# A change to a kernel

A Trainium2 kernel in raw Bass. Each change is traced through the code before it is run; then its result is given, and at the end why.

## The reference

~~~python
import numpy as np
import jax
import jax.numpy as jnp
def _softmax(x, axis=-1):
    return jax.nn.softmax(x, axis=axis)
def _gelu(x):
    return jax.nn.gelu(x, approximate=True)
def _silu(x):
    return jax.nn.silu(x)
def _sigmoid(x):
    return jax.nn.sigmoid(x)
def _layernorm(x, axis=-1, eps=1e-05):
    m = jnp.mean(x, axis=axis, keepdims=True)
    v = jnp.var(x, axis=axis, keepdims=True)
    return (x - m) / jnp.sqrt(v + eps)
def _scatter_add(tgt, idx, src, axis=0):
    return tgt.at[idx].add(src)
def _segment_sum(src, seg, n):
    return jax.ops.segment_sum(src, seg, n)
kernel_name = 'mk_cond_seq_d1_seqx_r4_0f0baf'
def setup_inputs(seed: int=0):
    np.random.seed(seed)
    _w = jnp.asarray
    def _rec_inputs():
        import jax
        import jax.numpy as jnp
        _rk = jax.random.key(seed)
        x = -0.0003482 + 1 * jax.random.normal(jax.random.fold_in(_rk, 1), (2, 1024, 288), jnp.float32)
        _lenS = 1024 - jax.random.randint(jax.random.fold_in(_rk, 7), (2,), 0, max(1, 1024 // 4) + 1, jnp.int32)
        _lenS2 = 1024 - jax.random.randint(jax.random.fold_in(_rk, 8), (2,), 0, max(1, 1024 // 4) + 1, jnp.int32)
        cond_1152 = -0.00342701 + 1.00097 * jax.random.normal(jax.random.fold_in(_rk, 11), (2, 288), jnp.float32)
        return (x, cond_1152)
    x, cond_1152 = _rec_inputs()
    def _L0_cond_setup():
        import jax, jax.numpy as jnp
        import numpy as np
        B, T, D, H = (64, 64, 288, 16)
        HD = D // H
        EPS = 1e-06
        def _ln(x):
            mu = jnp.mean(x, axis=-1, keepdims=True)
            var = jnp.var(x, axis=-1, keepdims=True)
            return (x - mu) * jax.lax.rsqrt(var + EPS)
        def _modulate(x, shift, scale):
            return x * (1.0 + scale[:, None, :]) + shift[:, None, :]
        def _attn(x, Wq, Wk, Wv, Wp, bp):
            b, t, d = x.shape
            q = (x @ Wq).reshape(b, t, H, HD).transpose(0, 2, 1, 3)
            k = (x @ Wk).reshape(b, t, H, HD).transpose(0, 2, 1, 3)
            v = (x @ Wv).reshape(b, t, H, HD).transpose(0, 2, 1, 3)
            scores = jnp.einsum('bhqd,bhkd->bhqk', q, k) / np.sqrt(HD)
            mask = jnp.triu(jnp.ones((t, t), bool), k=1)
            scores = jnp.where(mask, -jnp.inf, scores)
            w = jax.nn.softmax(scores, axis=-1)
            ctx = jnp.einsum('bhqk,bhkd->bhqd', w, v).transpose(0, 2, 1, 3).reshape(b, t, d)
            return ctx @ Wp + bp
        def _mlp(x, W1, b1, W2, b2):
            return jax.nn.silu(x @ W1 + b1) @ W2 + b2
        key = jax.random.key(seed)
        ks = jax.random.split(key, 12)
        s = lambda fan_in: 1.0 / np.sqrt(fan_in)
        return {'x': jax.random.normal(ks[0], (B, T, D), jnp.float32), 'c': jax.random.normal(ks[1], (B, D), jnp.float32), 'Wq': jax.random.normal(ks[2], (D, D), jnp.float32) * s(D), 'Wk': jax.random.normal(ks[3], (D, D), jnp.float32) * s(D), 'Wv': jax.random.normal(ks[4], (D, D), jnp.float32) * s(D), 'Wp': jax.random.normal(ks[5], (D, D), jnp.float32) * s(D), 'bp': jnp.zeros((D,), jnp.float32), 'W1': jax.random.normal(ks[6], (D, 4 * D), jnp.float32) * s(D), 'b1': jnp.zeros((4 * D,), jnp.float32), 'W2': jax.random.normal(ks[7], (4 * D, D), jnp.float32) * s(4 * D), 'b2': jnp.zeros((D,), jnp.float32), 'Wa': jax.random.normal(ks[8], (D, 6 * D), jnp.float32) * s(D), 'ba': jnp.zeros((6 * D,), jnp.float32)}
    _L0_cond_all = _L0_cond_setup()
    _L0_cond_in = {k: v for k, v in _L0_cond_all.items() if k in ('Wq', 'Wk', 'Wv', 'Wp', 'bp', 'W1', 'b1', 'W2', 'b2', 'Wa', 'ba')}
    del _L0_cond_all
    return {'x': x, 'cond_1152': cond_1152, 'L0_cond_Wq': _L0_cond_in['Wq'], 'L0_cond_Wk': _L0_cond_in['Wk'], 'L0_cond_Wv': _L0_cond_in['Wv'], 'L0_cond_Wp': _L0_cond_in['Wp'], 'L0_cond_bp': _L0_cond_in['bp'], 'L0_cond_W1': _L0_cond_in['W1'], 'L0_cond_b1': _L0_cond_in['b1'], 'L0_cond_W2': _L0_cond_in['W2'], 'L0_cond_b2': _L0_cond_in['b2'], 'L0_cond_Wa': _L0_cond_in['Wa'], 'L0_cond_ba': _L0_cond_in['ba']}
def reference(x, cond_1152, L0_cond_Wq, L0_cond_Wk, L0_cond_Wv, L0_cond_Wp, L0_cond_bp, L0_cond_W1, L0_cond_b1, L0_cond_W2, L0_cond_b2, L0_cond_Wa, L0_cond_ba):
    import jax
    import jax.numpy as jnp
    def _L0_cond_ref(x, c, Wq, Wk, Wv, Wp, bp, W1, b1, W2, b2, Wa, ba):
        import jax, jax.numpy as jnp
        import numpy as np
        B, T, D, H = (64, 64, 288, 16)
        HD = D // H
        EPS = 1e-06
        def _ln(x):
            mu = jnp.mean(x, axis=-1, keepdims=True)
            var = jnp.var(x, axis=-1, keepdims=True)
            return (x - mu) * jax.lax.rsqrt(var + EPS)
        def _modulate(x, shift, scale):
            return x * (1.0 + scale[:, None, :]) + shift[:, None, :]
        def _attn(x, Wq, Wk, Wv, Wp, bp):
            b, t, d = x.shape
            q = (x @ Wq).reshape(b, t, H, HD).transpose(0, 2, 1, 3)
            k = (x @ Wk).reshape(b, t, H, HD).transpose(0, 2, 1, 3)
            v = (x @ Wv).reshape(b, t, H, HD).transpose(0, 2, 1, 3)
            scores = jnp.einsum('bhqd,bhkd->bhqk', q, k) / np.sqrt(HD)
            mask = jnp.triu(jnp.ones((t, t), bool), k=1)
            scores = jnp.where(mask, -jnp.inf, scores)
            w = jax.nn.softmax(scores, axis=-1)
            ctx = jnp.einsum('bhqk,bhkd->bhqd', w, v).transpose(0, 2, 1, 3).reshape(b, t, d)
            return ctx @ Wp + bp
        def _mlp(x, W1, b1, W2, b2):
            return jax.nn.silu(x @ W1 + b1) @ W2 + b2
        mod = jax.nn.silu(c) @ Wa + ba
        sh_msa, sc_msa, g_msa, sh_mlp, sc_mlp, g_mlp = jnp.split(mod, 6, axis=1)
        x = x + g_msa[:, None, :] * _attn(_modulate(_ln(x), sh_msa, sc_msa), Wq, Wk, Wv, Wp, bp)
        x = x + g_mlp[:, None, :] * _mlp(_modulate(_ln(x), sh_mlp, sc_mlp), W1, b1, W2, b2)
        return x
    x = _L0_cond_ref(x, cond_1152, L0_cond_Wq, L0_cond_Wk, L0_cond_Wv, L0_cond_Wp, L0_cond_bp, L0_cond_W1, L0_cond_b1, L0_cond_W2, L0_cond_b2, L0_cond_Wa, L0_cond_ba)
    return x
_drawn_inputs = setup_inputs
def setup_inputs(seed=0):
    import zlib
    import numpy as np
    out = dict(_drawn_inputs(seed))
    spreads = {'L0_cond_bp': (0.0, 0.1),
     'L0_cond_b1': (0.0, 0.1),
     'L0_cond_b2': (0.0, 0.1),
     'L0_cond_ba': (0.0, 0.1)}
    factors = {}
    for name, (base, spread) in spreads.items():
        noise = np.random.default_rng([zlib.crc32(name.encode()), seed]).standard_normal(out[name].shape)
        drawn = base * np.exp(spread * noise) if base else spread * noise
        out[name] = jnp.asarray(drawn.astype(out[name].dtype))
    for name, factor in factors.items():
        out[name] = (out[name] * factor).astype(out[name].dtype)
    return out
~~~

## The kernel

This version passes the check below. Parts that the changes do not touch are left out, as marked.

~~~python
import numpy as np
import concourse.bass as bass
from concourse import mybir
def conditioned_transformer_block(nc, x, cond, Wq, Wk, Wv, Wp, bp, W1, b1, W2, b2, Wa, ba, out):
    f32, f32r, bf16, f16 = mybir.dt.float32, mybir.dt.float32r, mybir.dt.bfloat16, mybir.dt.float16
    ALU, ACT, AX = mybir.AluOpType, mybir.ActivationFunctionType, mybir.AxisListType
    B, L, D = x.shape
    P = nc.NUM_PARTITIONS
    H = 16
    HD = D // H
    F = W1.shape[1]
    EPS = 1e-6
    SCALE = 1.0 / float(np.sqrt(HD))
    NEG = -1e30
    TILES = B * L // P
    TQ = L // P
    CHUNK = 512
    CT = CHUNK // P
    FULL = D // P
    REM = D - FULL * P
    XC = D + 2 * REM
    RR = 3 * REM
    RB = RR + 2
    MF = F // P
# ... lines 25 to 28 left out
    HEADS = B * H
    SR = 3 * HD
    SM = SR + 2
    VP = HD + 1
    KC = 96
    NK = D // KC
    GROUPS = [[0], [1, 7], [2, 6], [3, 5], [4]]
    GW = [sum(L - P * kt for kt in g) for g in GROUPS]
    GOFF = [sum(GW[:g]) for g in range(len(GROUPS))]
    NG = len(GROUPS)
    PCOLS = sum(GW)
    KOFF = {}
    for g, kts in enumerate(GROUPS):
        at = GOFF[g]
        for kt in kts:
# ... lines 44 to 58 stand in the diff
        size = int(np.prod(shape[1:])) * (2 if dt in (bf16, f16) else 4)
        where = cursor[0] if at is None else at[0]
        t = nc.alloc_sbuf_tensor_at(name, shape, dt, offset=where)
        (cursor if at is None else at)[0] = where + (size + 31 & ~31)
        return t
# ... lines 64 to 66 left out
    gate = place("gate", [P, B, 2, D], f32)
# ... lines 68 to 78 left out
    ident = place("ident", [P, P], f32)
# ... lines 80 to 85 left out
    res = place("res", [P, 2, D], f32)
# ... lines 87 to 93 left out
    wa_sb = place("wa_sb", [P, NK, 6 * D], f32, a1)
    c_t = place("c_t", [P, NK, B], f32, a1)
    sc_t = place("sc_t", [P, NK, B], f32, a1)
    sc_b = place("sc_b", [P, NK, B, P], f32, a1)
    a2 = [area]
    q_st = place("q_st", [P, 2, L], f32r, a2)
    k_st = place("k_st", [P, 2, L], f32r, a2)
    mneg = place("mneg", [P, 3, P], f32, a2)
# ... lines 102 to 108 left out
    w1_h = place("w1_h", [P, FULL, F], f32r, a3)
    w1_r = place("w1_r", [P, F], f32r, a3)
    w2_r = place("w2_r", [P, D], f32r, a3)
# ... lines 112 to 116 left out
    w2_h = place("w2_h", [P, MF, D], f32r, a3)
    w2_l = place("w2_l", [P, MF, D], f32r, a3)
    v_at = max(a1[0], a2[0], a3[0])
# ... lines 120 to 125 stand in the diff
    raw2b = place("raw2b", [P, D], f32, ar)
    hs = place("hs", [P, 3, CHUNK], f32, ar)
    V_HEADS_1 = -(-3 * F * 4 // (TQ * 3 * VP * 2))
    V_HEADS_2 = -(-(3 * F + MF * D + D) * 4 // (TQ * 3 * VP * 2))
    assert V_HEADS_2 <= HEADS - 3
    assert max(av[0], ar[0]) <= nc.sbuf_usable_end, (av[0], ar[0], nc.sbuf_usable_end)
    from contextlib import ExitStack
    with ExitStack() as ctx:
        ps = ctx.enter_context(nc.psum_tensor("ps", [P, 8, 512], f32))
# ... lines 135 to 141 stand in the diff
            "pool_made", "consts_made", "silu_c", "cond_rows", "mod_mm", "mod_ready", "gate_mm", "gate_ready"))
        bias_split, mod2_mm = sem("bias_split"), sem("mod2_mm")
        wqkv_hi, wqkv_split, wp_hi, wp_split, w1_hi, w1_split, w2_hi, w2_split = (sem(n) for n in (
            "wqkv_hi", "wqkv_split", "wp_hi", "wp_split", "w1_hi", "w1_split", "w2_hi", "w2_split"))
        ln_step, std_ready, mod_copied, xn_ready, t_ready, y_ready, xh_ready, xl_ready, xt_used = (sem(n) for n in (
            "ln_step", "std_ready", "mod_copied", "xn_ready", "t_ready", "y_ready", "xh_ready", "xl_ready", "xt_used"))
        qk_ready, qk_hi, qk_evac, v_ready, v_hi, v_evac, v_mid, v_split = (sem(n) for n in (
# ... lines 149 to 152 left out
        ones_ready, max_ready, max_used, mt_ready, mt_hi, mt_used, st_ready, exp_done = (sem(n) for n in (
            "ones_ready", "max_ready", "max_used", "mt_ready", "mt_hi", "mt_used", "st_ready", "exp_done"))
        lo_vector, lo_pool, pv_ready, pv_used, rden_ready, ctx_ready = (sem(n) for n in (
# ... lines 156 to 165 left out
        slot2 = ps[:, 0:2, :].rearrange("p a c -> p (a c)")
        slot1 = ps[:, 2, :]
        st_slot = [ps[:, 3:5, :].rearrange("p a c -> p (a c)"), ps[:, 5:7, :].rearrange("p a c -> p (a c)")]
# ... lines 169 to 176 stand in the diff
            cols = slice(GOFF[g], GOFF[g] + GW[g])
            w = pt[r][:, cols]
# ... lines 179 to 183 left out
        def stack(tensor, r):
            return tensor[64 * (r % 2):64 * (r % 2) + SM, r // 2, :]
        def load_weight(eng, dst, src, signal):
            n = src.shape[1]
            eng.dma_start(dst[:, 0:FULL, 0:n], src[0:FULL * P, :].rearrange("(k p) n -> p k n", p=P)).then_inc(signal, 16)
            for i in range(3):
                eng.dma_start(dst[i * REM:(i + 1) * REM, FULL, 0:n], src[FULL * P:D, :]).then_inc(signal, 16)
        def load_bias(eng, dst, src, signal):
            for i in range(2):
# ... lines 193 to 201 stand in the diff
            for c in range(TQ // CT):
                load_tokens(c)
            for i, w in enumerate((Wq, Wk, Wv)):
                load_weight(sp, raw[:, :, i * D:(i + 1) * D], w, wqkv_in)
# ... lines 206 to 216 left out
            def load_stacks(n, r):
                q, k = stack(q_st, r).bitcast(f32), stack(k_st, r).bitcast(f32)
                for part, (qe, ke) in enumerate(((0, 0), (1, 0), (0, 1))):
                    to = slice(part * HD, (part + 1) * HD)
                    sp.dma_start(q[to, :], qk_dram[qe, 0, bass.ds(n * HD, HD), :]).then_inc(stacks_in[r], 16)
                    sp.dma_start(k[to, :], qk_dram[ke, 1, bass.ds(n * HD, HD), :]).then_inc(stacks_in[r], 16)
            def maximum_rows(n, r):
                sp.wait_ge(mt_used, n + 1)
                for e in range(2):
                    sp.dma_start(stack(q_st, r)[SR + e:SR + e + 1, :].bitcast(f32),
# ... lines 227 to 234 stand in the diff
                    maximum_rows(n - 1, (r - 1) % 3)
                if not isinstance(n, int) or 2 <= n and n + 1 < HEADS:
                    sp.wait_ge(st_ready, count(NG * (n - 1)))
                    load_stacks(n + 1, (r + 1) % 3)
# ... lines 239 to 259 left out
        def _(pool):
# ... lines 261 to 272 left out
            then_made(nc.gpsimd.affine_select(out=mask_t[:], in_=mask_t[:], compare_op=ALU.is_ge, fill=NEG,
# ... lines 274 to 279 stand in the diff
                for k in range(FULL):
# ... lines 281 to 285 left out
            def lo_of_transposed(cc, ci, par):
                for k in range(3):
                    pool.wait_ge(xh_ready, 3 * cc + k + 1)
                    if k < FULL:
                        nc.gpsimd.tensor_tensor(xl[:, par, k, :], y[:, par, k, :], xh[:, par, k, :].bitcast(f32),
                                                ALU.subtract).then_inc(xl_ready, 1)
                    else:
                        rows = slice(2 * REM, RR)
                        pool.wait_ge(xl_ready, 3 * ci + k + XL_CREDIT)
                        nc.gpsimd.tensor_tensor(xr[rows, par, :], y[rows, par, k, :], xr[rows, par, :].bitcast(f32),
                                                ALU.subtract).then_inc(xl_ready, 1)
                pool.wait_ge(xl_ready, 3 * (ci + 1) + XL_CREDIT)
# ... lines 298 to 300 left out
            def pool_first(j, last):
                for par in range(2):
# ... lines 303 to 313 stand in the diff
                pool_first(j, False)
            pool_first(B - 1, True)
            def pool_lo(n, r, g):
                pool.wait_ge(exp_done, NG * n + g + 1)
                lo_part(nc.gpsimd, n, r, g).then_inc(lo_pool, 1)
# ... lines 319 to 325 stand in the diff
                    pool.wait_ge(rden_ready, m + 1)
# ... lines 327 to 353 stand in the diff
                    for m in range(MF):
# ... lines 355 to 367 left out
        def _(act):
# ... lines 369 to 373 left out
            def round_weight(loaded, value, hi_done, dst_h, dst_r, src, n, rows):
                act.wait_ge(loaded, value)
                nc.scalar.activation(dst_h[:, :, :], src[:, 0:FULL, 0:n], ACT.Copy).then_inc(hi_done, 1)
                nc.scalar.activation(dst_r[0:rows, :], src[0:rows, FULL, 0:n], ACT.Copy).then_inc(hi_done, 1)
            def standard_deviation(g, j):
                act.wait_ge(ln_step, LN_STEPS * g + LN_STEPS - 1)
                rows = bass.ds(TQ * j, TQ)
                nc.scalar.activation(lnv[:, 4, rows], lnv[:, 3, rows], ACT.Sqrt).then_inc(std_ready, 1)
            def hi_of_transposed(cc, par, from_psum=False):
                act.wait_ge(xt_used, cc - 2 + 1 + XT_CREDIT)
                for k in range(3):
                    if from_psum:
                        act.wait_ge(t_ready, 3 * cc + k + 1)
                    else:
                        act.wait_ge(y_ready, 3 * cc + k + 1 + Y_CREDIT)
# ... lines 389 to 397 stand in the diff
                    c = 2 * j + par
                    for m, rows in enumerate(QKP):
# ... lines 400 to 416 stand in the diff
                m = n - 1
                act.wait_ge(pv_ready, count(m - 2))
                for g in range(NG):
                    act.wait_ge(st_ready, NG * m + g + 1)
# ... lines 421 to 428 left out
            def context_rows(j, par):
                for t in range(CT):
                    row = ctx_sb[:, CT * par + t, bass.ds(j, 1), :]
# ... lines 432 to 451 stand in the diff
                for par in range(2):
                    c = 2 * j + par
                    for m in range(MF):
                        act.wait_ge(w1_ready, MF * c + m + 1)
                        act.wait_ge(hl_ready, MF * c + m - 3 + 1 + HS_CREDIT)
                        nc.scalar.activation(hs[:, m % 3, :], ps[:, 3 + m % 3, :], ACT.Silu).then_inc(h_ready, 1)
# ... lines 458 to 465 left out
        def _(dve):
            for signal, credit in ((y_ready, Y_CREDIT), (xl_ready, XL_CREDIT), (xt_used, XT_CREDIT), (v_evac, V_CREDIT),
                                   (v_split, VS_CREDIT), (res1_ready, WP_CREDIT), (x2_ready, RES_CREDIT),
                                   (x3_ready, RES_CREDIT), (h_ready, H_CREDIT), (hl_ready, HS_CREDIT), (res2_ready, W2_CREDIT)):
                dve.sem_inc(signal, credit)
# ... lines 471 to 476 stand in the diff
            last.then_inc(v_split, 1)
            def tile_statistics(g, j, ready):
                for t in range(TQ):
                    ready(t)
                    nc.vector.bn_stats(stats[:, bass.ds(TQ * j + t, 1), :].rearrange("p a c -> p (a c)"),
                                       x_sb[:, bass.ds(TQ * j + t, 1), :].rearrange("p a c -> p (a c)")).then_inc(ln_step, 1)
# ... lines 483 to 496 left out
            def inverse_deviations(g, j):
                dve.wait_ge(std_ready, g + 1)
                rows = bass.ds(TQ * j, TQ)
                nc.vector.reciprocal(lnv[:, 5, rows], lnv[:, 4, rows]).then_inc(ln_step, 1)
                dve.wait_ge(ln_step, LN_STEPS * (g + 1))
            def normalized_rows(j, par):
                for t in range(CT):
                    tile = TQ * j + CT * par + t
                    mean, rstd = lnv[:, 0, bass.ds(tile, 1)], lnv[:, 5, bass.ds(tile, 1)]
                    nc.vector.tensor_scalar(xn[:, par, t:t + 1, 0:D], x_sb[:, bass.ds(tile, 1), :], mean, rstd,
                                            ALU.subtract, ALU.mult).then_inc(xn_ready, 1)
                    nc.vector.tensor_scalar(xn[:, par, t, D:XC].rearrange("p (e c) -> p e c", e=2),
                                            x_sb[:, bass.ds(tile, 1), FULL * P:D].to_broadcast([P, 2, REM]), mean, rstd,
                                            ALU.subtract, ALU.mult).then_inc(xn_ready, 1)
            def transposed(cc, ci, par, kind):
                for k in range(3):
                    rows = slice(0, P) if k < FULL else slice(0, RR)
                    dve.wait_ge(t_ready, 3 * cc + k + 1)
                    dve.wait_ge(xl_ready, 3 * (ci - 2) + k + 1 + XL_CREDIT)
                    nc.vector.tensor_scalar(y[rows, par, k, :], ps[rows, k, :], mod_now[rows, k, kind + 1:kind + 2],
                                            mod_now[rows, k, kind:kind + 1], ALU.mult, ALU.add).then_inc(y_ready, 1)
            def modulation_of(j, kind, value):
                for rows, ks in ((slice(0, P), slice(0, FULL)), (slice(0, RR), slice(FULL, 3))):
                    nc.vector.tensor_copy(mod_now[rows, ks, kind:kind + 2],
                                          modv[rows, bass.ds(j, 1), ks, kind:kind + 2].rearrange("p a k g -> p (a k) g")).then_inc(mod_copied, 1)
                dve.wait_ge(mod_copied, value)
            def bias_rows(hi_done, dst_r, src):
# ... lines 524 to 531 stand in the diff
                        nc.vector.tensor_scalar(modv[rows, b, ks, first + 1], mod_ps[rows, ks, first + 1, b], 1.0, None,
                                                ALU.add).then_inc(signal, 1)
# ... lines 534 to 537 left out
            for k in range(NK):
# ... lines 539 to 550 stand in the diff
                    c = 2 * j + par
                    if par == 0 and not last:
                        for tokens_in in x_in[TQ // CT:]:
# ... lines 554 to 556 left out
                    for m, rows in enumerate(QKP):
# ... lines 558 to 567 stand in the diff
                        dve.wait_ge(v_hi, CT * c + t + 1)
                        dve.wait_ge(v_split, CT * c + t - 2 + 1 + VS_CREDIT + 1)
                        nc.vector.tensor_tensor(v_res[:, t % 2, :].rearrange("p (h d) -> p h d", h=H),
                                                ps[:, 3 + t, 0:D].rearrange("p (h d) -> p h d", h=H), v_part(j, par, t)(0),
                                                ALU.subtract).then_inc(v_evac, 1)
# ... lines 573 to 576 left out
            dve_first(B - 1, True)
# ... lines 578 to 584 stand in the diff
                dve.wait_ge(mt_ready, n + 1)
                nc.vector.tensor_copy(m_t[0:TQ, r, 0, :], slot1[0:TQ, 0:P]).then_inc(mt_hi, 1)
# ... lines 587 to 589 left out
            def vector_lo(n, r, g):
                dve.wait_ge(exp_done, NG * n + g + 1)
# ... lines 592 to 599 left out
            def dve_head(n, r):
                fixed = isinstance(n, int)
                for s, i in enumerate(ORDER):
                    if s == 0 and (not fixed or 1 <= n <= HEADS):
                        split_maximum(n - 1, (r - 1) % 3)
                    if not fixed or n < HEADS:
                        dve.wait_ge(max_ready, TQ * n + s + 1)
                        src = (slot2 if s % 2 == 0 else slot1)[:, 0:(i + 1) * P]
                        nc.vector.tensor_reduce(mneg[:, r, i:i + 1], src, axis=AX.X, op=ALU.max, negate=True).then_inc(max_used, 1)
                    if s in LO_VECTOR_AT and (not fixed or 2 <= n <= HEADS + 1):
                        vector_lo(n - 2, (r - 2) % 3, LO_VECTOR_AT[s])
                    if s == SUMS_AT and (not fixed or 3 <= n <= HEADS + 2):
                        sums(n - 3, r)
# ... lines 613 to 623 stand in the diff
            def context_lo(cc, par):
                for k in range(3):
                    dve.wait_ge(xh_ready, 3 * cc + k + 1)
                    if k < FULL:
                        nc.vector.tensor_tensor(xl[:, par, k, :], ps[:, k, :], xh[:, par, k, :].bitcast(f32),
                                                ALU.subtract).then_inc(y_ready, 1)
                    else:
                        rows = slice(2 * REM, RR)
                        nc.vector.tensor_tensor(xr[rows, par, :], ps[rows, k, :], xr[rows, par, :].bitcast(f32),
# ... lines 633 to 666 stand in the diff
                    if par == 0 and not last:
                        tile_statistics(B + j + 1, j + 1, lambda t: dve.wait_ge(x2_ready, TQ * (j + 1) + t + 1 + RES_CREDIT))
# ... lines 669 to 689 left out
            dve_mlp(B - 1, True)
# ... lines 691 to 699 stand in the diff
                            for kk in range(NK):
                                rows = KC + 1 if kk == 0 else KC
                                last = mm(ps[p0:p0 + cols, bank, at:at + B],
                                          wa_sb[0:rows, kk, group * D + k * P:group * D + k * P + cols],
                                          sc_t[0:rows, kk, :], start=kk == 0, stop=kk == NK - 1)
                return last
            def gate_products(b, i):
# ... lines 707 to 719 stand in the diff
                    cols = slice(k * P, (k + 1) * P) if k < FULL else slice(FULL * P, XC)
                    rows = P if k < FULL else RR
                    pe.wait_ge(y_ready, 3 * (cc - 1) + k + 1 + Y_CREDIT)
                    for t in range(CT):
                        last = nc.tensor.transpose(ps[0:rows, k, t * P:(t + 1) * P], xn[:, par, t, cols], ident[:])
                    last.then_inc(t_ready, 1)
# ... lines 726 to 742 left out
            def pe_first(j, last):
                for par in range(2):
                    c = 2 * j + par
                    pe.wait_ge(xl_ready, 3 * (c + 1) + XL_CREDIT)
                    for m, rows in enumerate(QKP):
                        if m < CT:
                            pe.wait_ge(v_evac, CT * (c - 1) + m + 1 + V_CREDIT)
# ... lines 750 to 757 stand in the diff
                    pe.wait_ge(v_ready, CT * (c + 1))
                    pe.sem_inc(xt_used, 1)
            with pe.Fori(0, B - 1) as j:
                pe_first(j, False)
# ... lines 762 to 770 stand in the diff
                if fixed and n == WARM_AT:
                    warm = v_sb[:, 0, :, :].rearrange("p k c -> p (k c)")
                    for _ in range(8):
                        mm(ps[:, 7, 0:TQ * 3 * VP], ident_b[:], warm, start=True, stop=True)
# ... lines 775 to 780 stand in the diff
                        pe.wait_ge(max_used, count(TQ * n + s - 1))
                        if s == 1:
                            pe.wait_ge(mt_used, n)
                        slot = slot2 if s % 2 == 0 else slot1
                        for c0 in range(0, (i + 1) * P, CHUNK):
# ... lines 786 to 808 stand in the diff
                if g == 0:
                    pe.wait_ge(m_rows[r], 2 * 16 * (k3 + 1))
                pe.wait_ge(exp_done, count(NG * n + g - 1))
# ... lines 812 to 821 left out
            def weighted_values(n, r, i):
# ... lines 823 to 834 left out
                if i == TQ - 1:
                    last.then_inc(pv_ready, 1)
            for n in range(FIRST):
                pe_head(n, n % 3, n // 3, n)
            with pe.Fori(0, (HEADS - FIRST) // LOOPED) as j:
                for i in range(LOOPED):
# ... lines 841 to 850 stand in the diff
                    c = 2 * j + par
                    pe.wait_ge(y_ready, 3 * (2 * B + c + 1) + Y_CREDIT)
                    for t in range(CT):
                        pe.wait_ge(res1_ready, CT * (c - 1) + t + 1 + WP_CREDIT)
                        tokens_first(ps[:, 3 + t, 0:D], wp_h, wp_l, wp_r, slice(0, D), par, t, RB).then_inc(wp_ready, 1)
# ... lines 856 to 907 left out
~~~

## The check

Each version is built for the chip and then run in the instruction-level simulator with its race detector on. The run must end, and the outputs must be finite and agree with the reference within bounds. A version can fail by a data race, a semaphore race, a deadlock, NaN or inf, wrong values, a read of memory that it has not written, or a refusal by the build. The simulator fills memory that was never written with NaN and refuses most reads of bytes that still belong to an earlier tile.

## Change 1, to the kernel above

~~~diff
--- before.py
+++ after.py
@@ -44,15 +44,17 @@
             KOFF[kt] = at
             at += L - P * kt
     ORDER = [7, 3, 6, 2, 5, 1, 4, 0]
-    VALUES_AT = [[0, 1, 2, 3, 4], [5, 6], [7], [], [], [], [], []]
-    SCORES_T_AT = {2: 0, 3: 1, 4: 2, 5: 3, 6: 4}
-    LO_VECTOR_AT, SUMS_AT = {1: 1, 3: 4}, 4
+    VALUES_AT = [[2, 3, 4], [5], [6, 7], [], [], [], [], []]
+    EARLY_VALUES = [0, 1]
+    SCORES_T_AT = [[], [], [0], [1], [2], [3], [4], []]
+    LO_VECTOR_AT, SUMS_AT = {1: 1}, 4
     WARM_AT = 3
+    NEXT_AT = 2
     LN_STEPS = TQ + 8
     LOOPED = 6
     FIRST = HEADS % LOOPED + LOOPED
     GROUP_OF = {kt: g for g, kts in enumerate(GROUPS) for kt in kts}
-    VECTOR_LOS, POOL_LOS = [1, 4], [0, 2, 3]
+    VECTOR_LOS, POOL_LOS = [1], [0, 2, 3, 4]
     qk_dram = nc.dram_tensor("qk_scratch", [2, 2, B * D, L], f32).ap()
     cursor = [nc.sbuf_base + 63 & ~63]
     def place(name, shape, dt, at=None):
@@ -120,6 +122,7 @@
     av = [v_at]
     v_sb = place("v_sb", [P, HEADS, TQ, 3 * VP], bf16, av)
     v_res = place("v_res", [P, 2, D], f32, av)
+    ones = place("ones", [P, P], f32r, av)
     ar = [v_at]
     raw1 = place("raw1", [P, 3, F], f32, ar)
     raw2 = place("raw2", [P, MF, D], f32, ar)
@@ -135,7 +138,7 @@
         def sem(name):
             return ctx.enter_context(nc.semaphore(name))
         x_in = [sem(f"x_in{c}") for c in range(B * L // CHUNK)]
-        wa_rest_in = sem("wa_rest_in")
+        wa_rest_in, ones_in, mod2_ready = sem("wa_rest_in"), sem("ones_in"), sem("mod2_ready")
         cond_in, wa_in, wqkv_in, wp_in, w1_in, w2_in = (sem(n) for n in (
             "cond_in", "wa_in", "wqkv_in", "wp_in", "w1_in", "w2_in"))
         pool_made, consts_made, silu_c, cond_rows, mod_mm, mod_ready, gate_mm, gate_ready = (sem(n) for n in (
@@ -169,8 +172,8 @@
         pv = ps[:, 7, 0:TQ * 3 * VP].rearrange("p (i c) -> p i c", i=TQ)
         Y_CREDIT, XL_CREDIT, XT_CREDIT, V_CREDIT, VS_CREDIT = 3, 6, 2, CT, 2
         WP_CREDIT, RES_CREDIT, H_CREDIT, HS_CREDIT, W2_CREDIT = CT, 2, 3, 3, 2
-        MOD_BANK = 7
-        mod_ps = ps[:, MOD_BANK, 0:12 * B].rearrange("p (k g b) -> p k g b", k=3, g=4)
+        MOD_BANK, MOD2_BANK = 7, 3
+        GATE_BANKS = [0, 1, 2, 7]
         def v_part(j, par, t):
             return lambda i: v_sb[:, bass.ds(H * j, H), CT * par + t, i * VP:i * VP + HD]
         def lo_part(engine, n, r, g):
@@ -193,9 +196,6 @@
                 eng.dma_start(dst[i:i + 1, :], src.rearrange("(a n) -> a n", a=1)).then_inc(signal, 16)
         @block.sync
         def _(sp):
-            for k in range(NK):
-                with nc.allow_non_contiguous_dma(reason="the conditioning vector, a few hundred numbers"):
-                    sp.dma_start(c_t[0:KC, k, :], cond[:, k * KC:(k + 1) * KC].rearrange("b p -> p b")).then_inc(cond_in, 16)
             def load_tokens(c):
                 sp.dma_start(x_sb[:, c * CT:(c + 1) * CT, :],
                              x_tok[c * CHUNK:(c + 1) * CHUNK, :].rearrange("(t p) d -> p t d", p=P)).then_inc(x_in[c], 16)
@@ -227,8 +227,12 @@
                                  m_t[0:TQ, r, e, :].bitcast(f32)).then_inc(m_rows[r], 16)
             for m in range(5):
                 sp.wait_ge(qk_out[m], 16 * len(QK_RUNS[m]) * (B * L // CHUNK))
+            sp.wait_ge(v_ready, TILES)
+            load_stacks(0, 0)
             sp.wait_ge(ones_ready, 1)
-            load_stacks(0, 0)
+            for r in range(3):
+                sp.dma_start(stack(k_st, r)[SR:SM, :].bitcast(f32).rearrange("e (i c) -> e i c", i=TQ),
+                             ones[0:2, :].bitcast(f32).unsqueeze(1).to_broadcast([2, TQ, P])).then_inc(ones_in, 16)
             load_stacks(1, 1)
             def sp_head(n, r):
                 if not isinstance(n, int) or 1 <= n <= HEADS:
@@ -274,6 +278,9 @@
                                               base=0, pattern=[[1, P]], channel_multiplier=-1))
             pool.wait_ge(pool_made, 6)
             nc.gpsimd.tensor_copy(ident_b[:], ident[:]).then_inc(consts_made, 1)
+            for k in range(NK):
+                with nc.allow_non_contiguous_dma(reason="the conditioning vector, a few hundred numbers"):
+                    pool.dma_start(c_t[0:KC, k, :], cond[:, k * KC:(k + 1) * KC].rearrange("b p -> p b")).then_inc(cond_in, 16)
             pool.dma_start(wa_sb[0:KC, :, 2 * D:], Wa[:, 2 * D:].rearrange("(k p) n -> p k n", p=KC)).then_inc(wa_rest_in, 16)
             def split_weight(hi_done, split, dst_h, dst_l, dst_r, src, n):
                 pool.wait_ge(hi_done, 2)
@@ -303,11 +310,8 @@
                     if par == 0 or not last:
                         lo_of_transposed(2 * j + par + 1, 2 * j + par + 1, 1 - par)
                     for t in range(CT):
-                        n = CT * (2 * j + par) + t
                         dst = v_part(j, par, t)
-                        pool.wait_ge(v_evac, n + 1 + V_CREDIT)
-                        nc.gpsimd.tensor_copy(dst(1), v_res[:, t % 2, :].rearrange("p (h d) -> p h d", h=H)).then_inc(v_mid, 1)
-                        pool.wait_ge(v_mid, n + 1)
+                        pool.wait_ge(v_mid, CT * (2 * j + par) + t + 1)
                         nc.gpsimd.tensor_tensor(dst(2), v_res[:, t % 2, :].rearrange("p (h d) -> p h d", h=H), dst(1),
                                                 ALU.subtract).then_inc(v_split, 1)
             with pool.Fori(0, B - 1) as j:
@@ -319,7 +323,9 @@
             def pool_head(n, r):
                 if not isinstance(n, int) or 2 <= n <= HEADS + 1:
                     pool_lo(n - 2, (r - 2) % 3, 3)
-                if not isinstance(n, int) or 1 <= n <= HEADS:
+                if not isinstance(n, int) or 2 <= n <= HEADS + 1:
+                    pool_lo(n - 2, (r - 2) % 3, 4)
+                if not isinstance(n, int) or 1 <= n <= HEADS + 0:
                     pool_lo(n - 1, (r - 1) % 3, 0)
                 if not isinstance(n, int) or 3 <= n <= HEADS + 2:
                     m = n - 3
@@ -327,27 +333,28 @@
                     nc.gpsimd.tensor_tensor(
                         ctx_sb[:, :, :, :].rearrange("p i b d -> p i (b d)")[:, :, bass.ds(m * HD, HD)],
                         csum[:, r, :, 0:HD], rden[:, r, :].unsqueeze(2).to_broadcast([P, TQ, HD]), ALU.mult).then_inc(ctx_ready, 1)
-                if not isinstance(n, int) or 1 <= n <= HEADS:
+                if not isinstance(n, int) or 1 <= n <= HEADS + 0:
                     pool_lo(n - 1, (r - 1) % 3, 2)
             for n in range(FIRST):
                 pool_head(n, n % 3)
             with pool.Fori(0, (HEADS - FIRST) // LOOPED) as j:
                 for i in range(LOOPED):
                     pool_head(LOOPED * j + FIRST + i, (FIRST + i) % 3)
-            for n in range(HEADS, HEADS + 3):
+            for n in range(HEADS, HEADS + 2):
                 pool_head(n, n % 3)
             pool.wait_ge(w1_hi, 2)
             pool.wait_ge(pv_ready, HEADS - 1)
             for k in range(FULL):
                 nc.gpsimd.tensor_tensor(w1_l[:, k, :], raw1[:, k, :], w1_h[:, k, :].bitcast(f32), ALU.subtract).then_inc(w1_split, 1)
+            pool_head(HEADS + 2, (HEADS + 2) % 3)
             with pool.Fori(0, B) as j:
                 for t in range(TQ):
                     pool.wait_ge(res1_ready, TQ * j + t + 1 + WP_CREDIT)
                     xt = x_sb[:, bass.ds(TQ * j + t, 1), :]
                     nc.gpsimd.tensor_tensor(xt, xt, res[:, t % 2:t % 2 + 1, :], ALU.add).then_inc(x2_ready, 1)
+            lo_of_transposed(8, 4, 0)
             pool.wait_ge(w2_hi, 1)
             nc.gpsimd.tensor_tensor(w2_l[:, :, :], raw2[:, :, :], w2_h[:, :, :].bitcast(f32), ALU.subtract).then_inc(w2_split, 1)
-            lo_of_transposed(8, 4, 0)
             def pool_mlp(j, last):
                 for par in range(2):
                     c = 2 * j + par
@@ -389,9 +396,9 @@
                     rows = slice(0, P) if k < FULL else slice(0, RR)
                     src = ps[rows, k, :] if from_psum else y[rows, par, k, :]
                     nc.scalar.activation(xh[:, par, k, :] if k < FULL else xr[rows, par, :], src, ACT.Copy).then_inc(xh_ready, 1)
+            standard_deviation(0, 0)
             round_weight(wqkv_in, 12 * 16, wqkv_hi, wqkv_h, wqkv_r, raw, 3 * D, RR)
             round_weight(wp_in, 6 * 16, wp_hi, wp_h, wp_r, wp_stage, D, RB)
-            standard_deviation(0, 0)
             hi_of_transposed(0, 0)
             def act_first(j, last):
                 for par in range(2):
@@ -400,17 +407,26 @@
                         act.wait_ge(qk_out[m], 16 * len(QK_RUNS[m]) * c)
                         act.wait_ge(qk_ready, 5 * c + m + 1)
                         nc.scalar.activation(qk_st[0:rows, m, 0, :], ps[0:rows, 3 + m, :], ACT.Copy).then_inc(qk_hi, 1)
-                    if par == 0 and not last:
-                        standard_deviation(j + 1, j + 1)
-                    if par == 0 or not last:
-                        hi_of_transposed(c + 1, 1 - par)
-                    for t in range(CT):
-                        act.wait_ge(v_ready, CT * c + t + 1)
-                        nc.scalar.activation(v_part(j, par, t)(0), ps[:, 3 + t, 0:D].rearrange("p (h d) -> p h d", h=H),
-                                             ACT.Copy).then_inc(v_hi, 1)
+                        if m == NEXT_AT and par == 0 and not last:
+                            standard_deviation(j + 1, j + 1)
+                        if m == NEXT_AT and (par == 0 or not last):
+                            hi_of_transposed(c + 1, 1 - par)
+                    for t in range(CT + 1):
+                        if t < CT:
+                            act.wait_ge(v_ready, CT * c + t + 1)
+                            nc.scalar.activation(v_part(j, par, t)(0), ps[:, 3 + t, 0:D].rearrange("p (h d) -> p h d", h=H),
+                                                 ACT.Copy).then_inc(v_hi, 1)
+                        if t > 0:
+                            act.wait_ge(v_evac, CT * c + t + V_CREDIT)
+                            nc.scalar.activation(v_part(j, par, t - 1)(1), v_res[:, (t - 1) % 2, :].rearrange("p (h d) -> p h d", h=H),
+                                                 ACT.Copy).then_inc(v_mid, 1)
             with act.Fori(0, B - 1) as j:
                 act_first(j, False)
             act_first(B - 1, True)
+            for b in range(B):
+                for i in range(2):
+                    act.wait_ge(gate_mm, 2 * b + i + 1)
+                    nc.scalar.activation(gate[:, b, i, :], ps[:, GATE_BANKS[2 * b + i], 0:D], ACT.Copy).then_inc(gate_ready, 1)
             def act_head(n, r, i):
                 if isinstance(n, int) and not 1 <= n <= HEADS:
                     return
@@ -432,20 +448,21 @@
                     nc.scalar.activation(xn[:, par, t:t + 1, 0:D], row, ACT.Copy).then_inc(xn_ready, 1)
                     nc.scalar.activation(xn[:, par, t, D:XC].rearrange("p (e c) -> p e c", e=2),
                                          row[:, :, FULL * P:D].to_broadcast([P, 2, REM]), ACT.Copy).then_inc(xn_ready, 1)
+            act.wait_ge(st_ready, NG * HEADS)
+            round_weight(w1_in, 6 * 16, w1_hi, w1_h, w1_r, raw1, F, RB)
             act.wait_ge(pv_ready, HEADS - 2)
-            act.wait_ge(st_ready, NG * HEADS)
             for j in range(B):
                 act.wait_ge(ctx_ready, H * (j + 1))
                 act.wait_ge(t_ready, 3 * 2 * (B + j))
                 for par in range(2):
                     context_rows(j, par)
-                if j == 0:
-                    round_weight(w1_in, 6 * 16, w1_hi, w1_h, w1_r, raw1, F, RB)
+                if j == B - 1:
+                    act.wait_ge(w2_in, 3 * 16)
+                    act.wait_ge(pv_ready, HEADS)
+                    nc.scalar.activation(w2_h[:, :, :], raw2[:, :, :], ACT.Copy).then_inc(w2_hi, 1)
+                    nc.scalar.activation(w2_r[RR:RB, :], raw2b[RR:RB, :], ACT.Copy).then_inc(w2_hi, 1)
                 for par in range(2):
                     hi_of_transposed(2 * B + 2 * j + par, par, from_psum=True)
-            act.wait_ge(w2_in, 3 * 16)
-            nc.scalar.activation(w2_h[:, :, :], raw2[:, :, :], ACT.Copy).then_inc(w2_hi, 1)
-            nc.scalar.activation(w2_r[RR:RB, :], raw2b[RR:RB, :], ACT.Copy).then_inc(w2_hi, 1)
             standard_deviation(B, 0)
             hi_of_transposed(4 * B, 0)
             def act_mlp(j, last):
@@ -471,6 +488,7 @@
             nc.vector.memset(sc_t[:], 1.0).then_inc(cond_rows, 1)
             nc.vector.memset(minus1[:].bitcast(f32), -1.0)
             nc.vector.memset(xr[RR:RB, :, :].bitcast(f32), -1.0).then_inc(cond_rows, 1)
+            nc.vector.memset(ones[:].bitcast(f32), 1.0).then_inc(ones_ready, 1)
             nc.vector.memset(v_sb[:, :, :, HD:HD + 1], 1.0)
             for i in (1, 2):
                 last = nc.vector.memset(v_sb[:, :, :, i * VP + HD:(i + 1) * VP], 0.0)
@@ -524,8 +542,9 @@
                 dve.wait_ge(hi_done, 2)
                 nc.vector.scalar_tensor_tensor(dst_r[RR:RB, :], dst_r[RR:RB, :].bitcast(f32), ident[RR:RB, RR + 1:RR + 2],
                                                src[RR:RB, ...], ALU.mult, ALU.subtract).then_inc(bias_split, 1)
-            def modulations(first, ready, signal):
+            def modulations(first, bank, ready, signal):
                 dve.wait_ge(ready, 1)
+                mod_ps = ps[:, bank, 0:12 * B].rearrange("p (k g b) -> p k g b", k=3, g=4)
                 for b in range(B):
                     for rows, ks in ((slice(0, P), slice(0, FULL)), (slice(0, RR), slice(FULL, 3))):
                         nc.vector.tensor_copy(modv[rows, b, ks, first], mod_ps[rows, ks, first, b]).then_inc(signal, 1)
@@ -539,12 +558,12 @@
                 rows = KC + 1 if k == 0 else KC
                 nc.vector.tensor_copy(sc_b[0:rows, k, :, :], sc_t[0:rows, k, :].unsqueeze(2).to_broadcast([rows, B, P])).then_inc(silu_c, 1)
             inverse_deviations(0, 0)
-            for par in range(2):
-                normalized_rows(0, par)
-            modulations(0, mod_mm, mod_ready)
+            normalized_rows(0, 0)
+            modulations(0, MOD_BANK, mod_mm, mod_ready)
             dve.wait_ge(mod_ready, 4 * B)
             modulation_of(0, 0, 2)
             transposed(0, 0, 0, 0)
+            normalized_rows(0, 1)
             bias_rows(wp_hi, wp_r, wp_stage[:, FULL, :])
             def dve_first(j, last):
                 for par in range(2):
@@ -558,10 +577,10 @@
                         dve.wait_ge(qk_hi, 5 * c + m + 1)
                         nc.vector.tensor_tensor(qk_st[0:rows, m, 1, :], ps[0:rows, 3 + m, :], qk_st[0:rows, m, 0, :].bitcast(f32),
                                                 ALU.subtract).then_inc(qk_evac, 1)
-                    if par == 1 and not last:
-                        modulation_of(j + 1, 0, 2 * (j + 2))
-                    if par == 0 or not last:
-                        transposed(c + 1, c + 1, 1 - par, 0)
+                        if m == NEXT_AT and par == 1 and not last:
+                            modulation_of(j + 1, 0, 2 * (j + 2))
+                        if m == NEXT_AT and (par == 0 or not last):
+                            transposed(c + 1, c + 1, 1 - par, 0)
                     if par == 0 and not last:
                         inverse_deviations(j + 1, j + 1)
                     for t in range(CT):
@@ -578,7 +597,6 @@
             dve.wait_ge(v_ready, TILES)
             dve.wait_ge(wp_split, FULL + 1)
             dve.wait_ge(bias_split, 1)
-            nc.vector.memset(k_st[:].bitcast(f32), 1.0).then_inc(ones_ready, 1)
             nc.vector.memset(mneg[:], 0.0).then_inc(ones_ready, 1)
             dve.wait_ge(ones_ready, 2)
             def split_maximum(n, r):
@@ -613,11 +631,7 @@
             for n in range(FIRST):
                 dve_head(n, n % 3)
                 if n == 0:
-                    dve.wait_ge(gate_mm, 1)
-                    for b in range(B):
-                        for i in range(2):
-                            nc.vector.tensor_copy(gate[:, b, i, :], ps[:, 3 + 2 * b + i, 0:D]).then_inc(gate_ready, 1)
-                    modulations(2, mod2_mm, gate_ready)
+                    modulations(2, MOD2_BANK, mod2_mm, mod2_ready)
             with dve.Fori(0, (HEADS - FIRST) // LOOPED) as j:
                 for i in range(LOOPED):
                     dve_head(LOOPED * j + FIRST + i, (FIRST + i) % 3)
@@ -633,34 +647,36 @@
                                                 ALU.subtract).then_inc(y_ready, 1)
             for n in range(HEADS, HEADS + 2):
                 dve_head(n, n % 3)
-            for par in range(2):
-                context_lo(2 * B + par, par)
-            dve_head(HEADS + 2, (HEADS + 2) % 3)
             dve.wait_ge(w1_hi, 2)
             nc.vector.tensor_tensor(w1_r[REM:2 * REM, :], raw1[REM:2 * REM, FULL, :], w1_r[REM:2 * REM, :].bitcast(f32),
                                     ALU.subtract).then_inc(w1_split, 1)
             bias_rows(w1_hi, w1_r, raw1[:, FULL, :])
-            def gated_context(j):
-                for t in range(TQ):
-                    n = TQ * j + t
+            dve_head(HEADS + 2, (HEADS + 2) % 3)
+            for par in range(2):
+                context_lo(2 * B + par, par)
+            def gated_context(j, par):
+                for t in range(CT):
+                    n = TQ * j + CT * par + t
                     dve.wait_ge(wp_ready, n + 1)
                     dve.wait_ge(x2_ready, n - 2 + 1 + RES_CREDIT)
-                    nc.vector.tensor_tensor(res[:, t % 2:t % 2 + 1, :], ps[:, 3 + t % CT:4 + t % CT, 0:D],
+                    nc.vector.tensor_tensor(res[:, t % 2:t % 2 + 1, :], ps[:, 3 + t:4 + t, 0:D],
                                             gate[:, bass.ds(j, 1), 0, :], ALU.mult).then_inc(res1_ready, 1)
             with dve.Fori(0, B - 1) as j:
-                gated_context(j)
+                for par in range(2):
+                    gated_context(j, par)
                 for par in range(2):
                     context_lo(2 * B + 2 * (j + 1) + par, par)
             tile_statistics(B, 0, lambda t: dve.wait_ge(x2_ready, t + 1 + RES_CREDIT))
-            gated_context(B - 1)
             variances(B, 0)
+            gated_context(B - 1, 0)
+            inverse_deviations(B, 0)
+            modulation_of(0, 2, 2 * B + 2)
+            normalized_rows(0, 0)
+            gated_context(B - 1, 1)
+            transposed(4 * B, 2 * B, 0, 2)
+            normalized_rows(0, 1)
             dve.wait_ge(w2_hi, 2)
             bias_rows(w2_hi, w2_r, raw2b)
-            inverse_deviations(B, 0)
-            modulation_of(0, 2, 2 * B + 2)
-            for par in range(2):
-                normalized_rows(0, par)
-            transposed(4 * B, 2 * B, 0, 2)
             def dve_mlp(j, last):
                 for par in range(2):
                     c = 2 * j + par
@@ -691,9 +707,9 @@
         @block.tensor
         def _(pe):
             mm = nc.tensor.matmul
-            def modulation_products(first, bank):
-                for k in range(3):
-                    for g in (first, first + 1):
+            def modulation_products(ks, gs, bank):
+                for k in ks:
+                    for g in gs:
                         group = (0, 1, 3, 4)[g]
                         at = (k * 4 + g) * B
                         for p0, cols in ([(0, P)] if k < FULL else [(i * REM, REM) for i in range(3)]):
@@ -707,13 +723,13 @@
                 for kk in range(NK):
                     rows = KC + 1 if kk == 0 else KC
                     group = (2, 5)[i]
-                    last = mm(ps[:, 3 + 2 * b + i, 0:D], sc_b[0:rows, kk, b, :], wa_sb[0:rows, kk, group * D:(group + 1) * D],
+                    last = mm(ps[:, GATE_BANKS[2 * b + i], 0:D], sc_b[0:rows, kk, b, :], wa_sb[0:rows, kk, group * D:(group + 1) * D],
                               start=kk == 0, stop=kk == NK - 1)
                 return last
             pe.wait_ge(wa_in, 32)
             pe.wait_ge(silu_c, 1)
             pe.wait_ge(cond_rows, 2)
-            modulation_products(0, MOD_BANK).then_inc(mod_mm, 1)
+            modulation_products(range(3), (0, 1), MOD_BANK).then_inc(mod_mm, 1)
             def transposes(cc, par):
                 pe.wait_ge(xn_ready, 2 * CT * (cc + 1))
                 for k in range(3):
@@ -750,8 +766,8 @@
                         else:
                             pe.wait_ge(qk_evac, 5 * c)
                         weights_first(ps[:, 3 + m, :], wqkv_h, wqkv_l, wqkv_r, slice(m * P, (m + 1) * P), par, RR).then_inc(qk_ready, 1)
-                    if par == 0 or not last:
-                        transposes(c + 1, 1 - par)
+                        if m == NEXT_AT and (par == 0 or not last):
+                            transposes(c + 1, 1 - par)
                     for t in range(CT):
                         pe.wait_ge(qk_evac, 5 * c + t + 1)
                         tokens_first(ps[:, 3 + t, 0:D], wqkv_h, wqkv_l, wqkv_r, slice(2 * D, 3 * D), par, t, RR).then_inc(v_ready, 1)
@@ -762,9 +778,12 @@
             pe_first(B - 1, True)
             pe.wait_ge(y_ready, 3 * 2 * B + Y_CREDIT)
             pe.wait_ge(qk_evac, 5 * 2 * B)
-            pe.wait_ge(v_evac, TILES + V_CREDIT)
             pe.wait_ge(wa_rest_in, 16)
             pe.wait_ge(silu_c, 1 + NK)
+            for b in range(B):
+                for i in range(2):
+                    gate_products(b, i).then_inc(gate_mm, 1)
+            pe.wait_ge(gate_ready, 2 * B)
             def pe_head(n, r, k3, place_of):
                 fixed = isinstance(n, int)
                 q, k = stack(q_st, r), stack(k_st, r)
@@ -775,6 +794,9 @@
                 scores, maxima = not fixed or n < HEADS, not fixed or 1 <= n <= HEADS
                 values = not fixed or 3 <= n <= HEADS + 2
                 for s, i in enumerate(ORDER):
+                    if s == 0 and maxima:
+                        pe.wait_ge(max_used, TQ * n)
+                        nc.tensor.transpose(slot1[:, 0:P], mneg[:, (r - 1) % 3, :], ident[:]).then_inc(mt_ready, 1)
                     if scores:
                         if s == 0:
                             pe.wait_ge(stacks_in[r], 6 * 16 * (k3 + 1))
@@ -786,23 +808,24 @@
                             c1 = min(c0 + CHUNK, (i + 1) * P)
                             mm(slot[:, c0:c1], q[0:SR, i * P:(i + 1) * P], k[0:SR, c0:c1], start=True, stop=c1 < (i + 1) * P)
                         mm(slot[:, i * P:(i + 1) * P], ident_b[:], mask[:], start=False, stop=True).then_inc(max_ready, 1)
-                    if s == 0 and maxima:
-                        pe.wait_ge(max_used, TQ * n)
-                        nc.tensor.transpose(slot1[:, 0:P], mneg[:, (r - 1) % 3, :], ident[:]).then_inc(mt_ready, 1)
-                    if fixed and n == 0 and s < 2 * B:
-                        last = gate_products(s // 2, s % 2)
-                        if s == 2 * B - 1:
-                            last.then_inc(gate_mm, 1)
-                    if fixed and n == 0 and s == TQ - 1:
-                        modulation_products(2, MOD_BANK).then_inc(mod2_mm, 1)
+                    if fixed and n == 0 and s == 0:
+                        pe.wait_ge(v_evac, TILES + V_CREDIT)
+                    if fixed and n == 0 and s < 6:
+                        last = modulation_products((s // 2,), (2 + s % 2,), MOD2_BANK)
+                        if s == 5:
+                            last.then_inc(mod2_mm, 1)
                     if fixed and n == 1 and s == 0:
-                        pe.wait_ge(gate_ready, 2 * B + 4 * B)
+                        pe.wait_ge(mod2_ready, 4 * B)
+                        pe.wait_ge(ones_in, 3 * 16)
                         pe.wait_ge(v_split, TILES + 1 + VS_CREDIT)
                     if values:
                         for tile in VALUES_AT[s]:
                             weighted_values(n - 3, r, tile)
-                    if maxima and s in SCORES_T_AT:
-                        transposed_scores(n - 1, (r - 1) % 3, k3 if r else k3 - 1, SCORES_T_AT[s], place_of - 1)
+                    if s == TQ - 1 and (not fixed or 2 <= n <= HEADS + 1):
+                        for tile in EARLY_VALUES:
+                            weighted_values(n - 2, (r - 2) % 3, tile)
+                    for g in SCORES_T_AT[s] if maxima else ():
+                        transposed_scores(n - 1, (r - 1) % 3, k3 if r else k3 - 1, g, place_of - 1)
             def transposed_scores(n, r, k3, g, place_of):
                 q, k = stack(q_st, r), stack(k_st, r)
                 slot = slot_of(place_of, g)
@@ -841,10 +864,10 @@
                     pe_head(LOOPED * j + FIRST + i, (FIRST + i) % 3, LOOPED // 3 * j + (FIRST + i) // 3, FIRST + i)
             for n in range(HEADS, HEADS + 2):
                 pe_head(n, n % 3, n // 3, n)
+            pe_head(HEADS + 2, (HEADS + 2) % 3, (HEADS + 2) // 3, HEADS + 2)
             pe.wait_ge(mt_used, HEADS)
             for par in range(2):
                 transposes(2 * B + par, par)
-            pe_head(HEADS + 2, (HEADS + 2) % 3, (HEADS + 2) // 3, HEADS + 2)
             pe.wait_ge(exp_done, NG * HEADS)
             def projection(j):
                 for par in range(2):
~~~

### Trace

1. Hunks in order.
- Schedule tables: `VALUES_AT`, new `EARLY_VALUES = [0, 1]` and `NEXT_AT`. `WARM_AT = 3` stays. Lo group 4 moves from Vector to Pool.
- New SBUF tensor `ones`; new semaphores `ones_in`, `mod2_ready`.
- Second modulation goes to bank 3; gates go to banks 0, 1, 2, 7.
- `cond` DMAs move from sync to Pool. The `k_st` memset is replaced by DMAs from `ones`.
- The `v_mid` copy moves from Pool to Scalar. Next-chunk transposes move to m == 2.
- Gates: products run before head 0, and Scalar evacuates them.
- Tail: w1/w2 rounding, `context_lo`, `gated_context` and `normalized_rows` are reordered.
- PE head: the maxima transpose comes first, and early values run at s = 7.

2. Space. `v_sb` takes 32·8·57·2 = 29184 B and `v_res` 2304 B, so `ones` starts at v_at + 31488. The `ar` list is 13824 + 10368 + 1152 + 6144 = 31488 B and ends where `ones` begins. Growth is 512 B; the base is not printed, so the total cannot be formed.

3. Are the ones rows of `k_st` ready for their readers? `memset(ones...)` increments `ones_ready` to 1, and sync waits for 1 before its three DMAs. PE waits `ones_in` ≥ 48 at n = 1, s = 0, before the first `transposed_scores`. Direct scores read only `[0:SR]`. Later stack loads write only rows 0 to SR, so rows SR:SM persist.

4. Does `load_stacks(0, 0)` overwrite live bytes? It now waits `v_ready` ≥ 16, so every v matmul is complete. The old memset also waited for `wp_split` and `bias_split`. The wp bias work precedes `dve_first` on Vector, which v_ready depends on. The Pool wp split and the staging offsets are in omitted lines, so no fault can be shown.

5. First phase at m == 2. PE transposes c+1 after qk m = 2; Vector then does `transposed(c+1)`, Scalar `hi_of_transposed`. Scalar needs xt_used ≥ (c+1)-2+1+2 = c+2, which is the value after chunk c-1. At c = 0 that is 2, the credit. At c = 2 it is 4, after two chunks. No circular wait. At startup, transposes(0) needs xn_ready 8, and `normalized_rows(0, 0)` gives 4·2 = 8.

6. v path. Scalar's mid copy for tile t-1 waits v_evac ≥ CT·c+t+4, the exact count for that tile. Pool waits `v_mid`, then increments `v_split`. Vector's tile 2 waits v_split ≥ 0+2-2+1+2+1 = 4, which is the credit 2, the memset 1 and tile 0. That protects the two `v_res` slots from both readers.

7. Gates and modulation. Banks 0 to 2 are free through `y_ready` ≥ 15, and bank 7 through `qk_evac` ≥ 20. PE waits gate_ready ≥ 4 before head 0 uses slots 0 to 2. Bank 3 is written after v_evac ≥ 20; six products end at s = 5. Vector copies them after head 0, and PE waits `mod2_ready` ≥ 8 before transposed scores reuse bank 3. `modulations` issues 2 increments for each of 2 row groups per b, times B = 2, giving 8. Closed by those waits.

8. Lo order. Pool emits for head m: groups 0, 2 in head m+1, then 3, 4 in head m+2, before groups 0, 2 of m+1. The stream is 0, 2, 3, 4 per head, agreeing with `POOL_LOS = [0, 2, 3, 4]`. Early tiles 0 and 1 need key groups 0 and 1: Pool at head m+1 and Vector at head m+2, s = 1. Both precede s = 7. The wait formulas are omitted.

9. Does early use of `pv` meet anything else in bank 7? `pv = ps[:, 7, 0:TQ * 3 * VP]`, columns 0 to 455. FIRST = 32 % 6 + 6 = 8, so heads 0 to 7 are fixed integers. Head n = 2, s = 7: `2 <= n <= HEADS + 1` holds, so `weighted_values(0, 0, 0)` and `(0, 0, 1)` write tiles 0 and 1 of `pv` for head 0. They are not summed until `sums(0)` in Vector head 3 at s = 4.
Next on PE is head n = 3. Before its loop stands `if fixed and n == WARM_AT:`, and WARM_AT is 3. It runs eight times `mm(ps[:, 7, 0:TQ * 3 * VP], ident_b[:], warm, start=True, stop=True)`, the same 456 columns. Each starts with start=True, and the Trainium skill's PSUM page says such a matmul overwrites the elements it addresses.

10. Is the clobber repaired? Head 3 runs `VALUES_AT` = [[2,3,4],[5],[6,7],...], so only tiles 2 to 7 of head 0 are computed. Tiles 0 and 1 keep the warm result. Before the change all eight tiles were written at head 3 after the warm matmuls, so that block was harmless. Now it is not.

11. What value results? identity × `v_sb[:, 0, :, :]` leaves tile i of head 0 holding v hi, 1, mid, 0, lo, 0 for token 128·i+p. The sum gives v itself with denominator 1. Everything is finite: attention of head 0, batch 0, for 256 tokens becomes each token's own v rather than the causal average. The error is of order 1 in 18 of 288 context entries; it passes through `Wp` and the gate and reaches the output well above rounding. Both writers are on PE, where the skill's TensorE page says matmuls start and complete in order, so this is no race.

12. Tail. Scalar rounds w1 after st_ready ≥ 160; w1_h, w1_r and w2_r total 14976 B, inside the 16384 B of q_st and k_st if both lists start at `area`. Vector's w1_hi wait depends on PE head 32, not on head 34, so no cycle. xn_ready before transposes(8) is 32+32+8 = 72 = 8·9. `modulation_of` reaches 6 = 2B+2. w2_h is written after pv_ready ≥ 32. Pool's lo(8) before w2_l waits for Scalar and Vector work that does not need `w2_split` in the printed lines.

13. Ranking. The overwritten `pv` tiles are certain on every schedule. The remaining doubts rest on omitted placements. The forecast is a run that ends with finite but wrong outputs in batch 0, tokens 0 to 255.

Verdict before the run: it gives wrong values (chance of passing: 4 in 100).

### Result

The version gave wrong values.

~~~text
output 0 (2, 1024, 288): relative error 6.184e-02 (under 2e-2 is asked for); farthest at (0, 114, 282): 2.4655957221984863 for 0.620413064956665
~~~

## Trying a fix

Steps 9 to 11 found it: the relative error 6.184e-02 against 2e-2, farthest at (0, 114, 282), batch 0 and token 114, lies in tile 0, overwritten at `WARM_AT = 3`. A repair must run the warm matmuls before head 2's early values; `WARM_AT = 2` keeps both.

~~~diff
--- before.py
+++ after.py
@@ -49,5 +49,5 @@
     SCORES_T_AT = [[], [], [0], [1], [2], [3], [4], []]
     LO_VECTOR_AT, SUMS_AT = {1: 1}, 4
-    WARM_AT = 3
+    WARM_AT = 2
     NEXT_AT = 2
     LN_STEPS = TQ + 8
~~~

The warm block then precedes head 2's loop, so `EARLY_VALUES` at s = 7 are the later writers of `pv`. Its operands are ready: PE waited for `v_split` at head 1, s = 0. Bank 7's gate was evacuated under `gate_ready`, and `sums` first reads `pv` in head 3. The remaining risk is a second numerical fault behind this one, or the left-out body of `weighted_values`; the error's place in tile 0 makes either unlikely. Chance of passing: 93 in 100.

The patched version passed the check.

The run confirms that the printed order was the whole numerical fault in this check; the patched version was not run on a chip. The patch cures it and gives up nothing of the change; it only moves the warm-up one head earlier. The try's "A repair must run the warm matmuls before head 2's early values" is too strong: a warm-up output narrowed to the columns of `pv` after tiles 0 and 1 would also leave them intact.

## Why change 1 failed

The deciding rule is that a matmul which opens an accumulation group overwrites the output elements it addresses; it is on the Trainium skill's PSUM page. Before the change these lines were protected by `VALUES_AT`, which computed all eight tiles in head 3, after the warm-up. By the skill's TensorE page matmuls complete in program order, so a chip would produce wrong values too.

The trace in hindsight. The forecast was right, and by the real cause. Steps 9 and 10 decided it.

One overstatement is in step 11: "for 256 tokens becomes each token's own v rather than the causal average". Token 0 attends to itself alone, so its causal average is its own v, and 255 tokens change. The range in step 13, "tokens 0 to 255", should therefore start at token 1.

The other counts recount correctly: 31488 B for the `ar` list and for the start of `ones`, `v_split` 4, `mod2_ready` 8, `xn_ready` 72, 14976 B against 16384 B.

Steps 2, 4, 8 and 12 leaned in part on omitted lines: the area base, staging offsets, lo waits and the `a3` placements. The patched version passed with those lines unchanged, which settles them for the check only; chip behaviour was not run.

To carry over. When part of an accumulator's work is moved earlier, check every other write to the same PSUM columns, above all a one-off such as a warm-up matmul, that stands between the new write and the reader.
